# A change to a kernel

A Trainium2 kernel in raw Bass. Each change is traced through the code before it is run; then its result is given, and at the end why.

## The inputs

From the reference program:

~~~python
kernel_name = 'mk_adaln_d1_jaxref_r8_4675e3'
~~~

The reference program's inputs, by name, type and shape:

~~~text
L0_attn_x: float32 [16, 256, 128]
L0_attn_Wq: float32 [8, 128, 16]
L0_attn_bq: float32 [8, 16]
L0_attn_Wk: float32 [8, 128, 16]
L0_attn_bk: float32 [8, 16]
L0_attn_Wv: float32 [8, 128, 16]
L0_attn_bv: float32 [8, 16]
L0_attn_Wc2q: float32 [8, 16, 8]
L0_attn_bc2q: float32 [8, 8]
L0_attn_Wo: float32 [128, 128]
L0_attn_bo: float32 [128]
L0_attn_g1: float32 [128]
L0_attn_beta1: float32 [128]
L0_attn_g2: float32 [128]
L0_attn_beta2: float32 [128]
L0_attn_W1: float32 [128, 512]
L0_attn_b1: float32 [512]
L0_attn_Wm: float32 [512, 8]
L0_attn_bm: float32 [8]
L0_attn_Wqo: float32 [8, 512]
L0_attn_bqo: float32 [512]
L0_attn_W2: float32 [512, 128]
L0_attn_b2: float32 [128]
L0_ffn_W_exp: float32 [128, 512]
L0_ffn_b_exp: float32 [512]
L0_ffn_up_weights: float32 [9, 256, 2, 2]
L0_ffn_up_bias: float32 [512]
L0_ffn_down_weights: float32 [9, 256, 2, 2]
L0_ffn_W_con: float32 [512, 128]
L0_ffn_b_con: float32 [128]
L0_ffn_down_bias: float32 [128]
L0_c: float32 [16, 128]
L0_wmod: float32 [128, 768]
~~~

## The kernel

This version passes the check below. Parts that the changes do not touch are left out, as marked.

~~~python
from contextlib import ExitStack
import concourse.bass as bass
from concourse import mybir
F32 = mybir.dt.float32
F16 = mybir.dt.float16
I32 = mybir.dt.int32
BF16 = mybir.dt.bfloat16
ALU = mybir.AluOpType
ACT = mybir.ActivationFunctionType
AX = mybir.AxisListType
P = 128
B, S, D = 16, 256, 128
H, HD, NQ = 8, 16, 8
# ... lines 14 to 16 left out
TOK = PB * S
T = TOK // P
# ... lines 19 to 22 left out
HI, MID, LO = range(3)
# ... lines 24 to 31 left out
SUM_LEAST, SUM_MOST = 1e-20, 1e30
ROUND = 1.5 * 2.0 ** 23
# ... lines 34 to 41 stand in the diff
T_STEPS = ("T_z", "T_f0", "T_f1", "T_f2", "T_f3", "T_out")
PLAN = {
    "pe": ["A_q2+0 H0-1 H1-1 A_k+0", "A_k1+0", "P_o0-1 A_k2+0 H2-1 H3-1 A_v+0 P_o1-1 A_h+1", "P_at-1 T_z-2 A_qk+1", "P_u-1 T_f0-2", "T_f1-2", "T_f2-2 P_x1-1", "P_qm-1", "A_tk+1", "T_f3-2", "A_tq+1 T_out-2", "A_q+1", "P_qe-1 A_q1+1", "", "P_y-1", "", ""],
    "act": ["A_k1+0", "A_k2+0 E1-1 A_v+0", "A_h+1 P_at-1", "T_z-2", "", "T_f0-2 T_f1-2", "P_x1-1 A_hk+1", "A_hq+1 P_sin-1", "T_f2-2 T_f3-2 P_tanh-1", "A_hb+0", "A_q+1", "P_qe-1", "A_q1+1", "", "A_q2+1", "E0+0 A_k+1", ""],
# ... lines 46 to 49 left out
FINAL = {
    "pe": ["A_q2+0 H0-1 H1-1 A_k+0 H2-1 A_k1+0 P_o0-1", "H3-1 A_k2+0 P_o1-1", "P_at-1 T_z-2", "P_u-1", "", "T_f0-2 A_v+0 T_f1-2", "T_f2-2", "P_x1-1 P_qm-1", "", "T_f3-2", "", "P_qe-1 P_y-1", "T_out-2", "H0+0", "H1+0", "", "T_z-1", "H2+0 T_f0-1 P_o0/0 H3+0 T_f1-1 T_f2-1 P_o1/1 P_at/0 T_f3-1 P_u/0 P_at/1 P_u/1 T_out-1 P_x1/0 P_x1/1 P_qm/0 P_qm/1 P_qe/0 P_qe/1 P_y/0 P_y/1 T_z/0 T_f0/0 T_f1/0 T_f2/0 T_z/1 T_f0/1 T_f3/0 T_f1/1 T_f2/1 T_f3/1 T_out/0 T_out/1"],
    "act": ["A_k1+0 A_k2+0 E1-1", "P_at-1", "T_z-2", "A_hb+0", "", "T_f0-2 T_f1-2", "P_x1-1", "P_sin-1", "P_tanh-1 T_f2-2 P_qe-1 T_f3-2", "", "A_v+0", "", "", "", "", "", "", "E0+0 T_z-1 T_f0-1 E1+0 T_f1-1 T_f2-1 P_at/0 P_at/1 T_f3-1 P_x1/0 P_x1/1 P_sin/0 P_tanh/0 P_sin/1 P_tanh/1 P_qe/0 P_qe/1 T_z/0 T_f0/0 T_z/1 T_f1/0 T_f2/0 T_f0/1 T_f1/1 T_f2/1 T_f3/1 T_f3/0"],
    "dve": ["P_o0-1 P_o1-1", "", "", "P_u-1", "", "P_x1-1", "P_qm-1", "", "", "", "P_y-1", "", "", "P_v-1 P_x2-1", "T_out-2", "", "P_o0/0", "P_o1/1 P_u/0 P_u/1 P_x1/0 P_x1/1 T_out-1 P_qm/0 P_rr/0 P_qm/1 P_rr/1 P_tanh/0 P_tanh/1 P_y/0 P_y/1 P_v/0 P_v/1 P_x2/0 P_z/0 P_x2/1 P_z/1 T_out/0 T_out/1"],
# ... lines 54 to 66 stand in the diff
fid_mm sin_done tile_read cw_mm exp_done av_done o_ready
P_tO P_rec P_at P_tat P_atF P_umm P_s1 P_g1 P_r1 P_xh1 P_tx1 P_x1F P_qmm P_qm P_rr P_sin P_tanh P_cos P_qe
# ... lines 69 to 77 left out
def planned(engine, k, at, general=False):
# ... lines 79 to 94 left out
def build(nc, a, out):
    ctx = ExitStack()
    with ctx:
        def sb(name, shape, dt=F32):
            return ctx.enter_context(nc.sbuf_tensor(name, shape, dt))
        def pb(name, shape, dt=F32):
            return ctx.enter_context(nc.psum_tensor(name, shape, dt))
        s = {name: ctx.enter_context(nc.semaphore(name)) for name in SEMS}
        ident = sb("ident", [P, P])
# ... lines 104 to 106 left out
        wv = sb("wv", [P, P])
        wo = sb("wo", [P, P])
        wqk = sb("wqk", [P, P])
# ... lines 110 to 115 left out
        cols = sb("cols", [P, 16])
# ... lines 117 to 122 left out
        BQ, BK, BV, BO, G1, BETA1, B1, UPB, BQ_D, BK_D = 0, 1, 2, 3, 4, 5, 6, 10, 14, 15
# ... lines 124 to 126 left out
        hb_col = sb("hb_col", [P, 1])
# ... lines 128 to 138 left out
        qk = sb("qk", [P, 2, T, 64])
        sq = sb("sq", [P, 2, T, 64])
        n2 = sb("n2", [P, 64])
        n2c = sb("n2c", [P, 64])
        halves = sb("halves", [P, 64])
        slope = sb("slope", [P, 64])
# ... lines 145 to 158 left out
        rn = sb("rn", [P, 64])
        qn = sb("qn", [P, 2, T * H, NQ])
# ... lines 161 to 168 left out
        sines = sb("sines", [P, 2, 1024])
# ... lines 170 to 190 left out
        g_F = sb("g_F", [P, CH, TOK])
        o_T = sb("o_T", [P, T, D])
        score = [pb(f"score{i}", [P, 1024]) for i in range(2)]
        av = pb("av", [P, 512])
# ... lines 195 to 213 left out
        bias_parts = sb("bias_parts", [P, CH, CH])
        bias_sum = sb("bias_sum", [P, CH])
# ... lines 216 to 222 stand in the diff
        bcasts = xh1[:, 2, :]
        bcast1 = xh1[:, 3, :]
        sT = x2[:, 0, 0:B]
        wqT = x2[:, 1, :]
        wkT = x2[:, 2, :]
        blk = x2[:, 3, 0:64]
# ... lines 229 to 234 left out
        vec_rows = x2c[0:14, 3, :]
        vec_d = at_F[0:2, P:2 * P]
# ... lines 237 to 243 left out
        zero = sb("zero", [P, 1])
        idle = sb("idle", [P, 1])
        head_mask = sb("head_mask", [P, H])
        wc2q = sb("wc2q", [P, NQ])
# ... lines 248 to 254 stand in the diff
        def batches(h):
            return range(PB) if h is None else range(h, h + 1)
# ... lines 257 to 280 left out
        def first(n):
            return isinstance(n, int) and n == FIRST
        def stage_mats_of(op, mats, cols_of, stage, up, made):
            wide = [P, CH, 2, P // 2]
            column = cols_of[:, :, CH * stage:CH * stage + CH]
            if stage == (BLOCK_STAGES - 1 if up else 0):
                how = "p b (v k) -> p b v k" if up else "p b (k v) -> p b k v"
# ... lines 288 to 302 left out
        def general_pass(eng, pair, after=None):
# ... lines 304 to 312 left out
        def _(sp):
            def load(dst, src, sem="w_first"):
                sp.dma_start(dst, src).then_inc(s[sem], 16)
            def rest(dst, src):
                load(dst, src, "w_rest")
            def x_load(dst, sem, n, at):
                sp.dma_start(dst[:, :, :], x_d[at]).then_inc(s[sem], 16)
            x_load(x_a, "x_in", 0, 0)
            load(c_sb, a["L0_c"], "w_c")
# ... lines 322 to 341 stand in the diff
            rest(wm, a["L0_attn_Wm"].rearrange("(c k) q -> k c q", c=CH))
            rest(wqo[0:NQ, :], a["L0_attn_Wqo"])
# ... lines 344 to 346 left out
            sp.wait_ge(s["w_zero"], 1)
# ... lines 348 to 372 left out
            def keys_out(n, q):
                sp.wait_ge(s["k_ready"], 3 * n + 3)
                for i, piece in enumerate(K_BLOCKS):
                    sp.dma_start(ks[q][HD * i:HD * i + HD, :, :], k_parts[:, piece, :]).then_inc(s["ks_in"], 16)
            def queries_out(n, q):
                sp.wait_ge(s["q_ready"], 3 * n + 3)
                for i, piece in enumerate(Q_BLOCKS):
                    sp.dma_start(qs[q][HD * i:HD * i + HD, :, :], q_parts[:, piece, :]).then_inc(s["qs_in"], 16)
# ... lines 381 to 407 left out
            sp.wait_ge(s["pr_ev"], 2)
# ... lines 409 to 443 left out
        def _(pe):
            mm = nc.tensor.matmul
            def transposes(bank, tiles, eye=ident, first=0):
# ... lines 447 to 453 stand in the diff
                pe.wait_ge(s["w_mod"], 16)
                pe.wait_ge(s["pr_ev"], 1)
                for j, c in enumerate((1, 0, 4, 3)):
                    mm(score[1][:, B * j:B * j + B], wmod[:, D * c:D * c + D], sT, start=True, stop=True)
                for j, c in enumerate((2, 5)):
# ... lines 459 to 478 stand in the diff
                for c in range(CH):
                    last = nc.tensor.transpose(cp_[:, (NQ + 1) * c:(NQ + 1) * (c + 1)], wqo[:, P * c:P * c + P],
# ... lines 481 to 493 stand in the diff
            def fold_columns():
                pe.wait_ge(s["w_fold"], 16 * FOLD_LOADS)
                rows_n = BLOCK_STAGES * CH
                for base, tile, up in ((0, up_rows, True), (2 * rows_n, dn_rows, False)):
                    for r in range(2):
                        for c in range(2):
                            half, at = (c, r) if up else (r, c)
# ... lines 501 to 503 left out
                for i in range(4):
                    nc.tensor.transpose(cx_[:, 256 + 8 * i:264 + 8 * i],
                                        cross_rows.rearrange("p (i w) -> p w i", w=4)[:, i], ident[0:8, 0:8])
                for half in range(2):
# ... lines 508 to 514 stand in the diff
                                  wup[:, P * c:P * c + P].rearrange("p (k w) -> p w k", w=2)[:, half], ident[:, :],
                                  start=True, stop=True)
# ... lines 517 to 546 left out
            def chain_a(step, n, q):
# ... lines 548 to 552 left out
                elif step == "A_qk":
                    pe.wait_ge(s["h_ready"], n + 1)
                    if first(n):
                        pe.wait_ge(s["pr_ev"], 6)
# ... lines 557 to 559 left out
                elif step == "A_q":
                    if first(n):
                        pe.wait_ge(s["A_qk1"], 1)
                        pe.wait_ge(s["w_ident"], 8)
                    else:
                        pe.wait_ge(s["qf_ready"], n + 1)
                    mm(ca_[:, :], wq_d[:, :], h_F[q][:, :], start=True, stop=True).then_inc(s["A_qmm"], 1)
                elif step in ("A_q1", "A_q2"):
                    piece = HI if step == "A_q1" else MID
                    pe.wait_ge(s["q_ready"], 3 * n + 1 + piece)
                    mm(ca_[:, :], neg_eye[:, :], q_parts[:, piece, :], start=False, stop=True, skip_group_check=True)\
# ... lines 571 to 576 stand in the diff
                    pe.wait_ge(s["k_ready"], 3 * n + 1 + piece)
                    mm(ca_[:, :], neg_eye[:, :], k_parts[:, piece, :], start=False, stop=True, skip_group_check=True)\
# ... lines 579 to 591 stand in the diff
                    for g in range(2):
                        for t in range(T):
                            at = H * t + 4 * g
# ... lines 595 to 597 left out
                    last.then_inc(s[step], 1)
            def chain_p(step, n, q, h=None):
# ... lines 600 to 605 stand in the diff
                    else:
                        need(pe, s["P_v"], n)
# ... lines 608 to 645 left out
            def chain_t(step, n, q, h=None, alone=False):
                bank = bank_t(h)
                if step == "T_z":
# ... lines 649 to 651 left out
                    transposes(bank, [z[:, t, :] for t in tiles_in(h)], first=tiles_in(h)[0]).then_inc(sem("T_z", h), 1)
# ... lines 653 to 673 left out
            def norm_rows(n, m):
# ... lines 675 to 679 left out
                for u in range(2):
                    for k in range(2):
                        c = H * (2 * (m // 4) + k) + 2 * (m % 4) + u
                        at = S * u + P * k
# ... lines 684 to 697 left out
            def cosines(n, q, m):
                if m == 0:
                    pe.wait_ge(s["kfpad_in"], 64 * (n + 1))
                    pe.wait_ge(s["qf_ready"], n + 1)
# ... lines 702 to 710 left out
            def dots(n, q, m, general=False):
# ... lines 712 to 718 left out
                for u in range(2):
                    h = 2 * (m % 4) + u
                    for k in range(2):
                        at = 512 * u + S * k
# ... lines 723 to 732 left out
            def heads(n, q, w):
                b, g = w // 2, w % 2
                pe.wait_ge(s["exp_done"], TILES * n + 2 * w + 2)
# ... lines 736 to 742 stand in the diff
                for k in range(2):
                    for j in range(4):
                        last = mm(av[32 * j:32 * j + 32, S * g:S * g + S], v_T[q][:, 2 * b + k, 4 * g + j, :],
# ... lines 746 to 750 left out
            def body(n, q, at, general=False):
# ... lines 752 to 762 left out
                for k in range(2 * TILES):
# ... lines 764 to 766 left out
                        cosines(n, q, k)
                    else:
# ... lines 769 to 775 stand in the diff
                        else:
# ... lines 777 to 789 stand in the diff
            body(FIRST, 0, FIRST)
            body(1, 1, 1)
# ... lines 792 to 807 left out
            mm(av[0:1, 0:1], n_good[:, :], ones_col[:, :], start=True, stop=True).then_inc(s["flag_mm"], 1)
            general_pass(pe, general)
# ... lines 810 to 815 stand in the diff
            fn(kfpad[0][:, :, :].rearrange("p h t -> p (h t)"), zero[:, :].broadcast_to([P, H * TOK]), ACT.Copy)\
                .then_inc(s["zeroed"], 1)
            act.wait_ge(s["w_first"], 16 * FIRST_LOADS)
# ... lines 819 to 823 left out
            def chain_a(step, n, q):
                if step == "A_h":
                    if first(n):
                        act.wait_ge(s["pr_ev"], 2)
                    else:
                        act.wait_ge(s["modA_in"], 16 * n)
                    mod = mod_cols if first(n) else modA
                    act.wait_ge(s["A_tp"], n + 1)
                    for b in range(PB):
                        src = ca_[:, S * b:S * b + S]
                        last = fn(h_F[q][:, S * b:S * b + S], src, ACT.Identity, scale=mod[:, b, 0:1], bias=mod[:, b, 1:2])
                    last.then_inc(s["h_ready"], 1)
                elif step == "A_hb":
                    act.wait_ge(s["h_ready"], n + 1)
                    act.wait_ge(s["pr_bo"], 1)
                    need(act, s["P_umm"], n - 1)
# ... lines 840 to 845 stand in the diff
                    fn(q_parts[:, piece, :], ca_[:, :], ACT.Identity, bias=cols[:, BQ_D:BQ_D + 1]).then_inc(s["q_ready"], 1)
                elif step in ("A_k", "A_k1", "A_k2"):
                    piece = ("A_k", "A_k1", "A_k2").index(step)
                    if piece == HI:
                        need(act, s["ks_in"], 16 * BLOCKS * n)
                    act.wait_ge(s["A_kmm"], 3 * n + 1 + piece)
                    fn(k_parts[:, piece, :], ca_[:, :], ACT.Identity, bias=cols[:, BK_D:BK_D + 1]).then_inc(s["k_ready"], 1)
                elif step == "A_v":
                    act.wait_ge(s["A_vmm"], n + 1)
                    fn(v_T[q][:, :, :, 0:HD], ca_[:, :].rearrange("p (t h d) -> p t h d", t=T, h=H), ACT.Copy)\
                        .then_inc(s["v_ready"], 1)
                elif step in ("A_hk", "A_hq"):
                    side = int(step == "A_hk")
                    act.wait_ge(s["A_qn"], 2 * n + 2 - side)
                    fn(parts[:, side, :, slice(0, 4, 2) if side else slice(0, 2), :],
                       qn[:, side, :, :].unsqueeze(2).broadcast_to([P, T * H, 2, NQ]), ACT.Copy).then_inc(s["A_hi"], 1)
            def chain_h(step, n, q):
# ... lines 863 to 866 left out
                fn(o_F[:, b, :], av[:, :], ACT.Copy).then_inc(s["o_ready"], 1)
            def chain_p(step, n, q, h=None):
                if step == "P_at":
# ... lines 870 to 875 stand in the diff
                        .then_inc(sem("P_x1F", h), 1)
# ... lines 877 to 880 left out
                elif step == "P_tanh":
                    act.wait_ge(*due("P_qm", n + 1, h))
                    fn(qm_tanh[:, amps(h)], qm[:, amps(h)], ACT.Tanh).then_inc(sem("P_tanh", h), 1)
                elif step == "P_qe":
                    act.wait_ge(*due("P_tqe", n + 1, h))
# ... lines 886 to 891 stand in the diff
                        last = fn(h2_F[:, S * b:S * b + S], bank_t(h)[:, S * b:S * b + S], ACT.Identity,
# ... lines 893 to 899 left out
            def body(n, q, at, general=False):
# ... lines 901 to 912 left out
                for k in range(2 * TILES):
                    m = k % TILES
                    if k < TILES:
# ... lines 916 to 921 left out
                        fn(sines[:, m % 2, :], score[m % 2][:, :], ACT.Sin, scale=SIN_SCALE).then_inc(s["sin_done"], 1)
                    else:
                        act.wait_ge(s["tile_read"], 2 * TILES * n + TILES + m + 1)
# ... lines 925 to 935 stand in the diff
            body(FIRST, 0, FIRST)
# ... lines 937 to 954 left out
        def _(dve):
            v = nc.vector
            v.memset(zero[:, :], 0.0).then_inc(s["ones_ready"], 1)
# ... lines 958 to 964 left out
            for i in range(2):
                v.memset(v_T[i][:, :, :, HD:32], 1.0).then_inc(s["ones_ready"], 1)
            def taken(n_mm):
                dve.wait_ge(s["pr_mm"], n_mm)
            def scalars():
                taken(1)
                v.tensor_copy(sT, cp_[:, 0:B]).then_inc(s["pr_ev"], 1)
# ... lines 972 to 976 left out
                v.tensor_copy(mod_cols[:, :, 1], score[1][:, B:2 * B]).then_inc(s["pr_ev"], 1)
                taken(3)
                v.tensor_copy(cols[:, 0:14], av[:, 0:14]).then_inc(s["pr_ev"], 1)
                v.tensor_copy(x2[:, 1:3, :].rearrange("p a b -> p (a b)"), cx_[:, 0:256]).then_inc(s["pr_ev"], 1)
                dve.wait_ge(s["pr_ev"], 3)
                dve.wait_ge(s["w_mask"], 1)
                for dst, c in ((bcasts, BQ), (bcast1, BK)):
                    v.tensor_scalar(dst, ident[:, :], 0.0, cols[:, c:c + 1], ALU.mult, ALU.add)
                v.tensor_tensor(blk.rearrange("p (h q) -> p h q", h=H), wc2q[:, :].unsqueeze(1).broadcast_to([P, H, NQ]),
# ... lines 986 to 997 stand in the diff
                v.tensor_scalar(gate_s, gate, 0.0, 2.0, ALU.is_ge, ALU.mult)
# ... lines 999 to 1009 left out
            def rest_weights():
                for i in range(CH):
                    v.tensor_scalar(b1_cols[:, i, :], ident[:, :], 0.0, cols[:, B1 + i:B1 + i + 1], ALU.mult, ALU.add)
                taken(6)
                v.tensor_copy(w1T, cx_[:, :]).then_inc(s["pr_ev"], 1)
                taken(7)
                v.tensor_copy(wqoT.rearrange("p c q -> p (c q)"), cp_[:, 0:CH * (NQ + 1)]).then_inc(s["pr_ev"], 1)
            def products_out():
# ... lines 1018 to 1021 left out
                dve.wait_ge(s["w_rest"], 16 * REST_LOADS)
                v.tensor_tensor(wq2[:, :], cp_[0:NQ + 1, 128:128 + D], b2_rows, ALU.add).then_inc(s["pr_ev"], 1)
# ... lines 1024 to 1043 left out
            def fold_diagonals(side):
                dve.wait_ge(s["f_cross"], 5)
                v.tensor_tensor((up_diag[:, :, :], dn_diag)[side], ident[:, :].unsqueeze(1).broadcast_to([P, CH * CH, P]),
                                crossings[:, side, :].unsqueeze(2).broadcast_to([P, CH * CH, P]), ALU.mult)\
                    .then_inc(s[("f_updiag", "f_diag")[side]], 1)
            def fold(i):
# ... lines 1050 to 1057 left out
                v.tensor_tensor(bias_parts[:, :, :], crossings[:, 0, :].rearrange("p (r c) -> p r c", c=CH),
                                y_up[:, :, P].unsqueeze(1).broadcast_to([P, CH, CH]), ALU.mult).then_inc(s["f_updiag"], 1)
# ... lines 1060 to 1063 left out
                v.tensor_tensor(bup[:, :], bias_sum[:, :], cols[:, UPB:UPB + CH], ALU.add).then_inc(s["pr_done"], 1)
# ... lines 1065 to 1083 left out
            def normalise(c, tiles, outs, h=None):
                for t in tiles_in(h):
                    last = v.tensor_scalar(outs[:, t, :], tiles[t], agg[c][:, t, 0:1], rstd[c][:, t:t + 1],
                                           ALU.add, ALU.mult)
# ... lines 1088 to 1103 stand in the diff
                        .then_inc(s["A_n2"], 1)
                    dve.wait_ge(s["A_n2"], n + 1)
                    v.tensor_scalar(n2c[:, :], n2[:, :], TINY, None, ALU.max).then_inc(s["A_seed"], 1)
                    v.tensor_tensor(n2_least[:, :], n2_least[:, :], n2[:, :], ALU.min)
                    dve.wait_ge(s["A_seed"], 3 * n + 1)
                    v.tensor_scalar(rn[:, :].bitcast(I32), n2c[:, :].bitcast(I32), 1, None, ALU.logical_shift_right)\
                        .then_inc(s["A_seed"], 1)
# ... lines 1111 to 1116 stand in the diff
                    v.tensor_tensor(parts[:, side, :, slice(1, 4, 2) if side else slice(2, 4), :],
                                    qn[:, side, :, :].unsqueeze(2).broadcast_to([P, T * H, 2, NQ]),
                                    parts[:, side, :, 0:1, :].broadcast_to([P, T * H, 2, NQ]), ALU.subtract)\
                        .then_inc(s["A_lo"], 1)
                elif step == "A_tq":
                    dve.wait_ge(s["A_tq"], n + 1)
                    v.tensor_copy(qf[q][:, :, :].rearrange("p g t -> p (g t)"), ca16).then_inc(s["qf_ready"], 1)
                elif step == "A_tk":
                    dve.wait_ge(s["A_tk"], n + 1)
                    need(dve, s["kfpad_in"], 64 * n)
                    v.tensor_copy(kf[:, :, :].rearrange("p g t -> p (g t)"), ca16).then_inc(s["kf_ready"], 1)
# ... lines 1128 to 1239 left out
            def body(n, q, at, general=False):
# ... lines 1241 to 1249 left out
                if general:
                    v.tensor_tensor(norms[:, :], n2c[:, :], rn[:, :], ALU.mult).then_inc(s["G_norm"], 1)
                for k in range(2 * TILES):
# ... lines 1253 to 1262 left out
                    else:
                        dve.wait_ge(s["cw_mm"], TILES * n + m + 1)
                        v.scalar_tensor_tensor(prob[:, m, :], score[m % 2][:, :], 2.5, prob[:, m, :],
# ... lines 1266 to 1272 stand in the diff
                        elif step == "updiag":
                            fold_diagonals(0)
                        elif step == "dndiag":
                            fold_diagonals(1)
                        else:
# ... lines 1278 to 1290 stand in the diff
            body(1, 1, 1)
# ... lines 1292 to 1310 left out
            v.tensor_scalar(flag[:, :], av[0:1, 0:1], 96.0 * P - 0.5, None, ALU.is_lt).then_inc(s["flag_ready"], 1)
            general_pass(dve, general)
        @block.gpsimd
        def _(pool):
            g = nc.gpsimd
            g.memset(ident[:, :], 0.0).then_inc(s["w_ident"], 1)
            g.memset(ident16[:, :], 0.0).then_inc(s["w_ident"], 1)
            g.memset(head_mask[:, :], 1.0).then_inc(s["w_ident"], 1)
# ... lines 1319 to 1322 left out
            pool.wait_ge(s["w_ident"], 3)
            for eye in (ident, ident16):
                g.affine_select(out=eye[:, :], in_=eye[:, :], compare_op=ALU.not_equal, fill=1.0,
                                base=0, pattern=[[-1, P]], channel_multiplier=1).then_inc(s["w_ident"], 1)
            g.affine_select(out=head_mask[:, :], in_=head_mask[:, :], compare_op=ALU.is_ge, fill=0.0,
                            base=0, pattern=[[-HD, H]], channel_multiplier=1).then_inc(s["w_ident"], 1)
            pool.wait_ge(s["w_ident"], 6)
            g.affine_select(out=head_mask[:, :], in_=head_mask[:, :], compare_op=ALU.is_ge, fill=0.0,
                            base=HD - 1, pattern=[[HD, H]], channel_multiplier=-1).then_inc(s["w_mask"], 1)
            g.memset(b2_rows, 0.0).then_inc(s["w_zero"], 1)
            def stage_mats(i, up):
                if up:
                    if i == 0:
                        pool.wait_ge(s["f_mats"], 1)
                        pool.wait_ge(s["pr_mm"], 8)
# ... lines 1338 to 1380 left out
                g.tensor_tensor(halves[:, :], n2c[:, :], neg_half[:, :], ALU.mult).then_inc(s["A_rn"], 1)
# ... lines 1382 to 1384 left out
                    g.tensor_tensor(slope[:, :], rn[:, :], rn[:, :], ALU.mult).then_inc(s["A_rn"], 1)
                    pool.wait_ge(s["A_rn"], done + 4 * i + 2)
                    g.tensor_tensor(slope[:, :], slope[:, :], halves[:, :], ALU.mult).then_inc(s["A_rn"], 1)
                    pool.wait_ge(s["A_rn"], done + 4 * i + 3)
                    g.tensor_tensor(slope[:, :], slope[:, :], three_halves[:, :], ALU.add).then_inc(s["A_rn"], 1)
                    pool.wait_ge(s["A_rn"], done + 4 * i + 4)
                    g.tensor_tensor(rn[:, :], rn[:, :], slope[:, :], ALU.mult).then_inc(s["A_rn"], 1)
                pool.wait_ge(s["A_rn"], done + 13)
            def chain_a(step, n, q):
                if step == "A_stats":
                    moments("A", n, "A_sum", "A_agg", "A_rstd")
                elif step == "A_norm":
                    pool.wait_ge(s["A_rstd"], n + 1)
                    need(pool, s["A_tp"], n)
                    normalise("A", x_a, xh).then_inc(s["A_xh"], 1)
                elif step == "A_qk":
                    pool.wait_ge(s["A_qk1"], n + 1)
                    g.tensor_tensor(sq[:, :, :, :], qk[:, :, :, :], qk[:, :, :, :], ALU.mult).then_inc(s["A_qk2"], 1)
                elif step == "A_n2":
                    inverse_norms(n)
                    for side in (1, 0):
                        need(pool, s["A_lo"], 2 * n - side)
                        g.tensor_tensor(qn[:, side, :, :],
                                        qk[:, side, :, :].rearrange("p t (h q) -> p (t h) q", q=NQ),
                                        rn[:, 32 * side:32 * side + 32].unsqueeze(2).broadcast_to([P, 32, NQ]), ALU.mult)\
                            .then_inc(s["A_qn"], 1)
# ... lines 1411 to 1466 left out
            def body(n, q, at, general=False):
# ... lines 1468 to 1480 left out
                if at == PAIRS - 1:
                    steps(2 * TILES + 1)
            g.tensor_tensor(pair_eye[:, :], ident[:, 0:P // 2], ident[:, P // 2:P], ALU.add).then_inc(s["w_ident"], 1)
# ... lines 1484 to 1492 stand in the diff
            body(FIRST, 0, FIRST)
            body(1, 1, 1)
# ... lines 1495 to 1527 left out
~~~

## The check

Each version is built for the chip and then run in the instruction-level simulator with its race detector on. The run must end, and the outputs must be finite and agree with the reference within bounds. A version can fail by a data race, a semaphore race, a deadlock, NaN or inf, wrong values, a read of memory that it has not written, or a refusal by the build. The simulator fills memory that was never written with NaN and refuses most reads of bytes that still belong to an earlier tile. The race detector takes semaphore waits and drains, with what follows from them, as order. Queue order serves between TensorE's matmuls and transposes, except in the row-tile case below; on another engine it does not order a compute instruction's write after an earlier compute instruction's read, whatever the distance. It also counts as data races, when nothing orders them, two engines on one PSUM bank and 32-partition quadrant, reads included; two matmuls from different row tiles of one tiling mode into one bank and quadrant; and two Pool instructions in which different Q7 cores both read or both write the same 16 partitions, the cores being counted from each operand's start partition. A wait on an engine's compute instruction covers its earlier compute instructions. Most reads of SBUF or PSUM bytes last written under another tensor's name are refused, padding included.

## Change 1, to the kernel above

~~~diff
--- before.py
+++ after.py
@@ -34,8 +34,12 @@
 RSQRT_SEED = float(0x5F3759DF)
 A_STEPS = ("A_stats", "A_norm", "A_h", "A_hb", "A_qk", "A_n2", "A_hk", "A_lk", "A_tk", "A_hq", "A_lq", "A_tq",
            "A_q", "A_q1", "A_q2", "A_k", "A_k1", "A_k2", "A_v")
-FIRST_STEPS = ("A_stats", "A_norm", "A_h", "A_hb", "A_qk", "A_n2", "A_q", "A_q1", "A_q2", "A_k", "A_k1", "A_k2", "A_v",
-               "A_hk", "A_lk", "A_tk", "A_hq", "A_lq", "A_tq")
+FIRST_ORDER = {
+    "pe": "modulation weights A_h shared biases A_qk A_q A_q1 A_q2 A_tk A_tq A_k A_k1",
+    "act": "A_h A_q A_q1 A_q2 A_hk A_hq A_k A_k1",
+    "dve": "A_stats scalars A_qk A_n2 A_lk A_lq A_tk A_tq gates",
+    "pool": "A_stats A_norm zeros",
+}
 HEADS, HALVES = ("H0", "H1", "H2", "H3"), ("E0", "E1")
 P_STEPS = ("P_o0", "P_o1", "P_at", "P_u", "P_x1", "P_qm", "P_rr", "P_sin", "P_tanh", "P_qe",
            "P_y", "P_v", "P_x2", "P_z")
@@ -54,13 +58,13 @@
     "pool": ["", "", "", "P_u-1", "", "", "", "P_rr-1", "", "", "", "P_tanh-1", "P_y-1", "P_x2-1", "T_out-2", "P_z-1", "", "P_o1/1 P_o0/0 P_u/0 P_u/1 T_out-1 P_y/0 P_y/1 P_x2/0 P_x2/1 P_z/0 P_z/1"],
 }
 SETUP = {
-    "pe": {(0, 2): "columns", (0, 4): "up0", (0, 5): "up1", (0, 7): "up2", (0, 9): "up3", (0, 10): "up4 up5", (0, 11): "up6", (0, 12): "up7", (1, 4): "dn0", (1, 7): "dn1", (1, 8): "dn2 dn3", (1, 10): "dn4", (1, 12): "dn5 dn6", (1, 15): "dn7"},
-    "dve": {(0, 0): "products", (0, 2): "columns updiag", (0, 3): "up0", (0, 6): "up1", (0, 7): "up2", (0, 9): "up3 up4", (0, 10): "up5 up6", (0, 13): "up7", (0, 15): "dndiag"},
-    "act": {(1, 4): "dn0", (1, 6): "dn1 dn2", (1, 7): "dn3", (1, 9): "dn4", (1, 10): "dn5", (1, 12): "dn6 dn7"},
-    "pool": {(0, 1): "up0 up1", (0, 4): "up2", (0, 6): "up3 up4", (0, 10): "up5", (0, 11): "up6 dn0", (0, 15): "dn1", (1, 5): "dn2", (1, 7): "dn3", (1, 10): "dn4", (1, 11): "dn5", (1, 12): "dn6"},
+    "pe": {(0, 0): "A_k2 A_v", (0, 1): "turns", (0, 2): "products", (0, 4): "columns", (0, 6): "up0", (0, 7): "up1", (0, 9): "up2", (0, 11): "up3", (0, 12): "up4 up5", (0, 13): "up6", (0, 14): "up7", (1, 4): "dn0", (1, 7): "dn1", (1, 8): "dn2 dn3", (1, 10): "dn4", (1, 12): "dn5 dn6", (1, 15): "dn7"},
+    "dve": {(0, 1): "weights", (0, 2): "products", (0, 4): "columns updiag", (0, 5): "up0", (0, 8): "up1", (0, 9): "up2", (0, 11): "up3 up4", (0, 12): "up5 up6", (0, 15): "up7 dndiag"},
+    "act": {(0, 0): "A_k2 A_v", (0, 3): "A_hb", (1, 4): "dn0", (1, 6): "dn1 dn2", (1, 7): "dn3", (1, 9): "dn4", (1, 10): "dn5", (1, 12): "dn6 dn7"},
+    "pool": {(0, 3): "up0 up1", (0, 6): "up2", (0, 8): "up3 up4", (0, 12): "up5", (0, 13): "up6", (0, 14): "dn0", (1, 2): "dn1", (1, 5): "dn2", (1, 7): "dn3", (1, 10): "dn4", (1, 11): "dn5", (1, 12): "dn6"},
 }
 SEMS = """
-w_mod w_first w_rest w_zero w_ident w_mask ones_ready
+w_mod w_v w_first w_rest w_zero w_ident w_mask ones_ready
 x_in modA_in modP_in xp_in rows_in ks_in qs_in kfpad_in stored
 A_sum A_agg A_rstd A_xh A_tp h_ready A_qkmm A_qk1 A_qk2 A_n2 A_seed A_rn A_qn A_qmm q_ready A_kmm k_ready
 A_vmm v_ready A_hi A_lo A_tq A_tk qf_ready kf_ready
@@ -216,7 +220,7 @@
         wmod = prob[:, 0, 0:6 * D]
         w1 = o_F[:, 0, :]
         w1T = o_F[:, 1, :]
-        w2 = sines[:, 1, 0:512]
+        w2 = g_F[:, 0, :]
         b_blocks = at_F[0:CH, 0:P]
         c_sb = xh1[0:B, 0, :]
         c_silu = xh1[0:B, 1, :]
@@ -248,7 +252,7 @@
         x_d = a["L0_attn_x"].rearrange("b s d -> (b s) d").rearrange("(n t p) d -> n p t d", t=T, p=P)
         out_d = out.rearrange("b s d -> (b s) d").rearrange("(n t p) d -> n p t d", t=T, p=P)
         block = ctx.enter_context(nc.Block())
-        FIRST_LOADS, REST_LOADS, FOLD_LOADS = 14, 11, 7
+        FIRST_LOADS, REST_LOADS, FOLD_LOADS = 13, 11, 7
         FIRST = 0
         def tiles_in(h):
             return range(T) if h is None else range(2 * h, 2 * h + 2)
@@ -322,20 +326,10 @@
             load(wmod, a["L0_wmod"], "w_mod")
             for w, name in ((wq, "L0_attn_Wq"), (wk, "L0_attn_Wk")):
                 load(w[:, :].rearrange("f (h d) -> f h d", h=H), a[name].rearrange("h f d -> f h d"))
-            vecs = [("L0_attn_bq", "h d -> (h d)"), ("L0_attn_bk", "h d -> (h d)"), ("L0_attn_bv", "h d -> (h d)"),
-                    ("L0_attn_bo", None), ("L0_attn_g1", None), ("L0_attn_beta1", None),
-                    ("L0_attn_b1", None), ("L0_ffn_up_bias", None)]
-            at = 0
-            for name, how in vecs:
-                v = a[name].rearrange(how) if how else a[name]
-                v = v.rearrange("(r n) -> r n", n=P)
-                load(vec_rows[at:at + v.shape[0], :], v)
-                at += v.shape[0]
-            assert at == 14
+            load(wc2q[:, :], a["L0_attn_Wc2q"].rearrange("h d q -> (h d) q"))
             load(wo[:, :], a["L0_attn_Wo"])
-            load(wc2q[:, :], a["L0_attn_Wc2q"].rearrange("h d q -> (h d) q"))
             load(bc2q_row, a["L0_attn_bc2q"].rearrange("h q -> (h q)").partition_broadcast(P))
-            load(wv[:, :].rearrange("f (h d) -> f h d", h=H), a["L0_attn_Wv"].rearrange("h f d -> f h d"))
+            load(wv[:, :].rearrange("f (h d) -> f h d", h=H), a["L0_attn_Wv"].rearrange("h f d -> f h d"), "w_v")
             for j, name in enumerate(("L0_attn_g2", "L0_attn_beta2", "L0_ffn_b_con", "L0_ffn_down_bias")):
                 rest(vec16[:, j, :], a[name].partition_broadcast(B))
             rest(w1, a["L0_attn_W1"])
@@ -447,7 +441,7 @@
                 for t, tile in enumerate(tiles, first):
                     last = nc.tensor.transpose(bank[:, P * t:P * t + P], tile, eye[:, :])
                 return last
-            def first_products():
+            def modulation():
                 pe.wait_ge(s["w_ident"], 4)
                 pe.wait_ge(s["pr_silu"], 1)
                 nc.tensor.transpose(cp_[:, 0:B], c_silu, ident[0:B, 0:B]).then_inc(s["pr_mm"], 1)
@@ -459,20 +453,20 @@
                     last = mm(score[1][0:B, 512 + D * j:512 + D * j + D], sT, wmod[:, D * c:D * c + D],
                               start=True, stop=True)
                 last.then_inc(s["pr_mm"], 1)
+            def weight_transposes():
                 pe.wait_ge(s["w_first"], 16 * FIRST_LOADS)
                 transposes(cx_, [wq[:, :], wk[:, :]])
                 nc.tensor.transpose(av[:, 0:14], vec_rows, ident[0:14, 0:14]).then_inc(s["pr_mm"], 1)
-                pe.wait_ge(s["pr_ev"], 3)
-                mm(score[0][:, 512:513], wo[:, :], cols[:, BV:BV + 1], start=True, stop=True)\
-                        .then_inc(s["pr_mm"], 1)
-                chain_a("A_h", 0, 0)
+            def shared_products():
                 pe.wait_ge(s["pr_ev"], 5)
+                mm(score[0][:, 0:64], wqT, blk, start=True, stop=True)
+                mm(score[0][:, 64:128], wkT, blk, start=True, stop=True).then_inc(s["pr_mm"], 1)
+            def bias_products():
                 pe.wait_ge(s["pr_silu"], 2)
-                nc.tensor.transpose(av[:, BQ_D:BK_D + 1], vec_d, ident[0:2, 0:2])
-                mm(score[0][:, 0:64], wqT, blk, start=True, stop=True)
-                mm(score[0][:, 64:128], wkT, blk, start=True, stop=True)
-                mm(score[0][:, 128:192], bcasts, blk, start=True, stop=True)
-                mm(score[0][:, 192:256], bcast1, blk, start=True, stop=True).then_inc(s["pr_mm"], 1)
+                mm(score[0][:, 512:576], bcasts, blk, start=True, stop=True)
+                mm(score[0][:, 576:640], bcast1, blk, start=True, stop=True)
+                mm(score[0][:, 640:641], wo[:, :], cols[:, BV:BV + 1], start=True, stop=True)
+                nc.tensor.transpose(av[:, BQ_D:BK_D + 1], vec_d, ident[0:2, 0:2]).then_inc(s["pr_mm"], 1)
             def rest_transposes():
                 pe.wait_ge(s["w_rest"], 16 * REST_LOADS)
                 transposes(cx_, [w1[:, P * c:P * c + P] for c in range(CH)]).then_inc(s["pr_mm"], 1)
@@ -481,13 +475,13 @@
                                                ident[0:NQ + 1, 0:NQ + 1])
                 last.then_inc(s["pr_mm"], 1)
             def rest_products():
-                pe.wait_ge(s["pr_ev"], 7)
+                pe.wait_ge(s["pr_ev"], 8)
                 for c in range(CH):
                     mm(av[:, 0:NQ], w1T[:, P * c:P * c + P], wm[:, c, :], start=c == 0, stop=c == CH - 1)
                 for c in range(CH):
                     last = mm(av[:, NQ:2 * NQ], b1_cols[:, c, :], wm[:, c, :], start=c == 0, stop=c == CH - 1)
                 last.then_inc(s["pr_mm"], 1)
-                pe.wait_ge(s["pr_ev"], 8)
+                pe.wait_ge(s["pr_ev"], 9)
                 for c in range(CH):
                     last = mm(cp_[0:NQ + 1, 128:128 + D], wqoT[:, c, :], w2[:, D * c:D * c + D], start=c == 0, stop=c == CH - 1)
                 last.then_inc(s["pr_mm"], 1)
@@ -508,7 +502,7 @@
                     last = mm(cx_[64 * half:64 * half + 64, 288:288 + CH],
                               b_blocks.rearrange("c (k w) -> c w k", w=2)[:, half], ident[0:CH, 0:CH], start=True, stop=True)
                 last.then_inc(s["f_cols"], 1)
-                pe.wait_ge(s["pr_ev"], 9)
+                pe.wait_ge(s["pr_ev"], 10)
                 for c in range(CH):
                     for half in range(2):
                         last = mm(cp_[64 * half:64 * half + 64, P * c:P * c + P],
@@ -571,6 +565,7 @@
                         .then_inc(s["A_qmm"], 1)
                 elif step == "A_k":
                     pe.wait_ge(s["q_ready"], 3 * n + 3)
+                    pe.wait_ge(s["qf_ready"], n + 1)
                     mm(ca_[:, :], wk_d[:, :], h_F[q][:, :], start=True, stop=True).then_inc(s["A_kmm"], 1)
                 elif step in ("A_k1", "A_k2"):
                     piece = HI if step == "A_k1" else MID
@@ -579,13 +574,15 @@
                         .then_inc(s["A_kmm"], 1)
                 elif step == "A_v":
                     pe.wait_ge(s["k_ready"], 3 * n + 3)
+                    if first(n):
+                        pe.wait_ge(s["w_v"], 16)
                     for t in range(T):
                         last = mm(ca_[:, P * t:P * t + P], h_F[q][:, P * t:P * t + P], wv[:, :], start=True, stop=True)
                     last.then_inc(s["A_vmm"], 1)
                 elif step in ("A_tk", "A_tq"):
                     side = step == "A_tk"
                     if first(n):
-                        pe.wait_ge(s["v_ready"], 1)
+                        pe.wait_ge(s["q_ready"], 3)
                     if not side:
                         pe.wait_ge(s["kf_ready"], n + 1)
                     pe.wait_ge(s["A_lo"], 2 * n + 2 - side)
@@ -600,6 +597,8 @@
                 bank = bank_p(h)
                 if step in ("P_o0", "P_o1"):
                     b = step == "P_o1"
+                    if first(n) and not b:
+                        pe.wait_ge(s["pr_done"], 1)
                     pe.wait_ge(s["o_ready"], PB * n + b + 1)
                     if b and h is None:
                         pe.wait_ge(s["P_at"], PB * n + 1)
@@ -736,7 +735,9 @@
                 if w == 0:
                     need(pe, s["T_g"], CH * (n + 1 - 2))
                     pe.wait_ge(s["v_ready"], n + 1)
-                    if not first(n):
+                    if first(n):
+                        pe.wait_ge(s["pr_ev"], 10)
+                    else:
                         pe.wait_ge(s["f_z"], BLOCK_STAGES + 1)
                 if g == 0:
                     need(pe, s["o_ready"], PB * n + b)
@@ -769,7 +770,13 @@
                         dots(n, q, k - TILES, general)
                     steps(k + 1)
                     for step in setup("pe", n, k):
-                        if step == "columns":
+                        if step[0] == "A":
+                            chain_a(step, FIRST, 0)
+                        elif step == "turns":
+                            rest_transposes()
+                        elif step == "products":
+                            rest_products()
+                        elif step == "columns":
                             fold_columns()
                         elif step[0] == "u":
                             fold_up(int(step[2:]))
@@ -777,13 +784,16 @@
                             fold_dn(int(step[2:]))
                 if at == PAIRS - 1:
                     steps(2 * TILES + 1)
-            first_products()
-            for step in FIRST_STEPS:
-                if step == "A_q1":
-                    rest_transposes()
-                if step == "A_tk":
-                    rest_products()
-                if step != "A_h":
+            for step in FIRST_ORDER["pe"].split():
+                if step == "modulation":
+                    modulation()
+                elif step == "weights":
+                    weight_transposes()
+                elif step == "shared":
+                    shared_products()
+                elif step == "biases":
+                    bias_products()
+                else:
                     chain_a(step, 0, 0)
             for step in early("pe"):
                 chain_a(step, 1, 1)
@@ -810,6 +820,16 @@
         @block.scalar
         def _(act):
             fn = nc.scalar.activation
+            vecs = [("L0_attn_bq", "h d -> (h d)"), ("L0_attn_bk", "h d -> (h d)"), ("L0_attn_bv", "h d -> (h d)"),
+                    ("L0_attn_bo", None), ("L0_attn_g1", None), ("L0_attn_beta1", None),
+                    ("L0_attn_b1", None), ("L0_ffn_up_bias", None)]
+            at = 0
+            for name, how in vecs:
+                v = a[name].rearrange(how) if how else a[name]
+                v = v.rearrange("(r n) -> r n", n=P)
+                act.dma_start(vec_rows[at:at + v.shape[0], :], v).then_inc(s["w_first"], 16)
+                at += v.shape[0]
+            assert at == 14
             act.wait_ge(s["ones_ready"], 1)
             act.wait_ge(s["w_c"], 16)
             fn(c_silu, c_sb, ACT.Silu).then_inc(s["pr_silu"], 1)
@@ -840,6 +860,8 @@
                     fn(hb_F[q][:, :], h_F[q][:, :], ACT.Identity, bias=hb_col[:, :]).then_inc(s["hb_ready"], 1)
                 elif step in ("A_q", "A_q1", "A_q2"):
                     piece = ("A_q", "A_q1", "A_q2").index(step)
+                    if first(n) and piece == HI:
+                        act.wait_ge(s["pr_ev"], 7)
                     if piece == HI:
                         need(act, s["qs_in"], 16 * BLOCKS * n)
                     act.wait_ge(s["A_qmm"], 3 * n + 1 + piece)
@@ -870,6 +892,8 @@
                     act.wait_ge(*due("P_tat", n + 1, h))
                     fn(at_F[:, toks(h)], bank_p(h)[:, toks(h)], ACT.Copy).then_inc(sem("P_atF", h), 1)
                 elif step == "P_x1":
+                    if h == 0:
+                        fn(idle[:, :], zero[:, :], ACT.Silu)
                     act.wait_ge(*due("P_tx1", n + 1, h))
                     fn(x1_F[:, toks(h)], bank_p(h)[:, toks(h)], ACT.Identity,
                        scale=cols[:, G1:G1 + 1], bias=cols[:, BETA1:BETA1 + 1])\
@@ -886,6 +910,8 @@
                     fn(qe_F[:, toks(h)], bank_p(h)[0:NQ + 1, toks(h)], ACT.Copy).then_inc(sem("P_qeF", h), 1)
             def chain_t(step, n, q, h=None, alone=False):
                 if step == "T_z":
+                    if h == 0:
+                        fn(idle[:, :], zero[:, :], ACT.Gelu)
                     act.wait_ge(s["modP_in"], 16 * (n + 1))
                     act.wait_ge(*due("T_z", n + 1, h))
                     for b in batches(h):
@@ -925,11 +951,14 @@
                         fn(prob[:, m, :], prob[:, m, :], ACT.Exp, scale=0.05).then_inc(s["exp_done"], 1)
                     steps(k + 1)
                     for step in setup("act", n, k):
+                        if step[0] == "A":
+                            chain_a(step, FIRST, 0)
+                            continue
                         act.wait_ge(s["f_dn"], int(step[2:]) + 1)
                         fn(wdn[:, :, :].rearrange("p c d -> p (c d)"), av[:, :], ACT.Copy).then_inc(s["f_z"], 1)
                 if at == PAIRS - 1:
                     steps(2 * TILES + 1)
-            for step in FIRST_STEPS:
+            for step in FIRST_ORDER["act"].split():
                 chain_a(step, 0, 0)
             for step in early("act"):
                 chain_a(step, 1, 1)
@@ -986,12 +1015,12 @@
                                 head_mask[:, :].unsqueeze(2).broadcast_to([P, H, NQ]), ALU.mult)\
                     .then_inc(s["pr_ev"], 1)
                 taken(4)
-                v.tensor_tensor(hb_col[:, :], score[0][:, 512:513], cols[:, BO:BO + 1], ALU.add).then_inc(s["pr_bo"], 1)
+                v.tensor_copy(wqk[:, :], score[0][:, 0:P]).then_inc(s["pr_ev"], 1)
                 taken(5)
+                v.tensor_tensor(hb_col[:, :], score[0][:, 640:641], cols[:, BO:BO + 1], ALU.add).then_inc(s["pr_bo"], 1)
                 v.tensor_copy(cols[:, BQ_D:BK_D + 1], av[:, BQ_D:BK_D + 1])
-                v.tensor_copy(wqk[:, :], score[0][:, 0:P])
                 v.tensor_tensor(bqk_row[:, :].rearrange("p (s c) -> p s c", s=2),
-                                score[0][:, P:2 * P].rearrange("p (s c) -> p s c", s=2),
+                                score[0][:, 512:512 + P].rearrange("p (s c) -> p s c", s=2),
                                 bc2q_row.unsqueeze(1).broadcast_to([P, 2, 64]), ALU.add).then_inc(s["pr_ev"], 1)
             def gates():
                 dve.wait_ge(s["w_rest"], 16 * REST_LOADS)
@@ -1088,16 +1117,39 @@
                 return last
             def tiles_of(x):
                 return [x[:, P * t:P * t + P] for t in range(T)]
+            def first_norms():
+                dve.wait_ge(s["A_seed"], 3)
+                v.tensor_scalar(halves[:, :], n2c[:, :], -0.5, None, ALU.mult).then_inc(s["A_rn"], 1)
+                for i in range(3):
+                    if i:
+                        dve.wait_ge(s["A_rn"], 4 * i + 1)
+                    v.tensor_tensor(slope[:, :], rn[:, :], rn[:, :], ALU.mult).then_inc(s["A_rn"], 1)
+                    dve.wait_ge(s["A_rn"], 4 * i + 2)
+                    v.tensor_tensor(slope[:, :], slope[:, :], halves[:, :], ALU.mult).then_inc(s["A_rn"], 1)
+                    dve.wait_ge(s["A_rn"], 4 * i + 3)
+                    v.tensor_scalar(slope[:, :], slope[:, :], 1.5, None, ALU.add).then_inc(s["A_rn"], 1)
+                    dve.wait_ge(s["A_rn"], 4 * i + 4)
+                    v.tensor_tensor(rn[:, :], rn[:, :], slope[:, :], ALU.mult).then_inc(s["A_rn"], 1)
+                dve.wait_ge(s["A_rn"], 13)
+                for side in (1, 0):
+                    v.tensor_tensor(qn[:, side, :, :], qk[:, side, :, :].rearrange("p t (h q) -> p (t h) q", q=NQ),
+                                    rn[:, 32 * side:32 * side + 32].unsqueeze(2).broadcast_to([P, 32, NQ]), ALU.mult)\
+                        .then_inc(s["A_qn"], 1)
             def chain_a(step, n, q):
                 if step == "A_stats":
                     dve.wait_ge(s["x_in"], 16 * (n + 1))
                     stats("A", [x_a[:, t, :] for t in range(T)], "A_sum")
                 elif step == "A_qk":
                     dve.wait_ge(s["A_qkmm"], n + 1)
+                    if first(n):
+                        dve.wait_ge(s["pr_ev"], 7)
                     need(dve, s["A_qn"], 2 * n)
                     v.tensor_tensor(qk[:, :, :, :], ca_[:, :].rearrange("p (t s c) -> p s t c", t=T, s=2),
                                     bqk_row[:, :].rearrange("p (s c) -> p s c", s=2).unsqueeze(2)
                                     .broadcast_to([P, 2, T, 64]), ALU.add).then_inc(s["A_qk1"], 1)
+                    if first(n):
+                        dve.wait_ge(s["A_qk1"], 1)
+                        v.tensor_tensor(sq[:, :, :, :], qk[:, :, :, :], qk[:, :, :, :], ALU.mult).then_inc(s["A_qk2"], 1)
                 elif step == "A_n2":
                     dve.wait_ge(s["A_qk2"], n + 1)
                     v.tensor_reduce(n2[:, :], sq[:, :, :, :].rearrange("p s t (h q) -> p (s t h) q", q=NQ), AX.X, ALU.add)\
@@ -1111,6 +1163,8 @@
                     dve.wait_ge(s["A_seed"], 3 * n + 2)
                     v.tensor_scalar(rn[:, :].bitcast(I32), rn[:, :].bitcast(I32), -1.0, RSQRT_SEED, ALU.mult, ALU.add)\
                         .then_inc(s["A_seed"], 1)
+                    if first(n):
+                        first_norms()
                 elif step in ("A_lk", "A_lq"):
                     side = int(step == "A_lk")
                     dve.wait_ge(s["A_hi"], 2 * n + 2 - side)
@@ -1266,7 +1320,9 @@
                                                ALU.mult, ALU.add).then_inc(s["tile_read"], 1)
                     steps(k + 1)
                     for step in setup("dve", n, k):
-                        if step == "products":
+                        if step == "weights":
+                            rest_weights()
+                        elif step == "products":
                             products_out()
                         elif step == "columns":
                             fold_columns()
@@ -1278,13 +1334,13 @@
                             fold(int(step[2:]))
                 if at == PAIRS - 1:
                     steps(2 * TILES + 1)
-            for step in FIRST_STEPS:
-                chain_a(step, 0, 0)
-                if step == "A_norm":
+            for step in FIRST_ORDER["dve"].split():
+                if step == "scalars":
                     scalars()
-                if step == "A_n2":
-                    rest_weights()
+                elif step == "gates":
                     gates()
+                else:
+                    chain_a(step, 0, 0)
             for step in early("dve"):
                 chain_a(step, 1, 1)
             body(FIRST, 0, FIRST)
@@ -1484,9 +1540,10 @@
             pool.wait_ge(s["w_ident"], 7)
             g.tensor_scalar(neg_eye[:, :], ident[:, :], -1.0, 0.0, ALU.mult, ALU.add).then_inc(s["w_ident"], 1)
             pool.wait_ge(s["w_zero"], 1)
-            for step in FIRST_STEPS:
-                chain_a(step, 0, 0)
-                if step == "A_norm":
+            for step in FIRST_ORDER["pool"].split():
+                if step != "zeros":
+                    chain_a(step, 0, 0)
+                else:
                     g.memset(kfpad[1][:, :, :].rearrange("p h t -> p (h t)"), 0.0).then_inc(s["zeroed"], 1)
             for step in early("pool"):
                 chain_a(step, 1, 1)
~~~

### Trace

**Step 1. The hunks in order.**
- `FIRST_ORDER` replaces `FIRST_STEPS` with one list per engine.
- `SETUP` shifts the up-fold, and moves A_k2, A_v, A_hb, "turns", "weights" and "products" into body 0.
- `SEMS` gains `w_v`; `w2` moves from `sines[:,1]` to `g_F[:,0,:]`; `FIRST_LOADS` goes from 14 to 13.
- Sync: the vector loads go to the Activation queue, wc2q moves earlier, and wv signals `w_v`.
- PE: `first_products` is split in three; the bias products go to score[0] columns 512 to 640; `pr_ev` thresholds rise by one.
- PE: A_k waits for `qf_ready`, A_v for `w_v`, A_tk/A_tq for `q_ready`, P_o0 for `pr_done`, and H0 for `pr_ev` 10.
- Act: eight DMAs, a `pr_ev` 7 wait, idle Silu/Gelu activations for h == 0, and A steps in setup.
- DVE: wqk and biases are evacuated separately, `first_norms` is added, the first `sq` moves there, and gates run last.
- Pool: only stats, norm and the zero memset remain for the first pair.

**Step 2. Load counts.** Sync puts wq, wk, wc2q, wo and bc2q on `w_first`: 5. Act adds eight vectors: 13 in all. Every waiter asks for 16*13 = 208, the full total, so partial completions cannot fill it. PE's A_v reads wv after `pe.wait_ge(s["w_v"], 16)`; later pairs follow on the same queue. The counts agree.

**Step 3. `pr_mm` and `pr_ev`.** `pr_mm`: silu transpose 1, modulation 2, weights 3, shared 4, biases 5, w1 6, wqo 7, wm products 8, wq2 9. DVE's `taken(4)` reads score[0][:,0:128] and `taken(5)` reads 640 and 512 to 639, which matches. `pr_ev`: sT 1, mod 2, cols 3, x2 4, blk 5, wqk 6, bqk_row 7, w1T 8, wqoT 9, wq2 10. PE's A_qk still waits for 6 and needs only wqk. bqk_row is read on DVE after `dve.wait_ge(s["pr_ev"], 7)`, and act reads BQ_D after its own wait for 7. rest_products uses 8 and 9, and columns uses 10. Every number lands on its producer.

**Step 4. Bank conflict at the split?** PE may write bias products while DVE copies `score[0][:, 0:P]`. A score tile is 1024 fp32, two banks, and columns 512 upward are the second. No group there accumulates, so clearing `has_written` over the bank harms nothing (the Trainium skill, PSUM page: bits are cleared, not data). `av[:,14:16]` is written after PE passed `pr_ev` 5, later than DVE's read of av at 3.

**Step 5. ca_ ownership in the new order.** A_qk is read by DVE (`A_qk1`), and A_q waits for it. A_q..A_q2 end at `q_ready` 3, which A_tk now waits for. kf_ready frees ca16 for A_tq. A_k waits for `qf_ready` 1. A_k1 waits for k_ready 1 and A_k2 for 2, and A_v waits for 3. Could A_h of pair 1 break into the open A_k sum? A_h+1 sits in slot 2, run by `steps(2)` at k=1, after setup (0,0). Act has the same order. `early` is left out; the printed PE and act plans have no +2 entries for it to hoist.

**Step 6. DVE `first_norms`.** A_seed reaches 3 before it. A_rn: halves give 1, and three trips of 4 give 13. Trip 0 waits for 2, 3, 4; trip 1 for 5, 6, 7, 8; the last for 9 to 12; then 13. Each read after a write has its wait, and slope is rewritten only after the rn product that read it (5, 9). Pool's pair 1 starts at 13. Are mixed increments a semaphore race? Pool needs DVE's later seeds, on an instruction that covers the older DVE ones. For pair 1 DVE rewrites rn after `need(dve, s["A_qn"], 2 * n)` = 2, covering its own qn reads. Pool's `sq` write waits for A_qk1 = 2, after DVE's first reduction. Ordered.

**Step 7. Act and PE in body 0: deadlock?** Act runs Sin(0), then A_k2. PE does cosines(0), then A_k2 with k_ready 2 already given by act's A_k1. cosines(0) waits for `kfpad_in` 64. If sync placed keys_out (k_ready 3) before the first kfpad transfers, a cycle would close; those sync lines are left out. The steady plan has A_k1 and A_k2 inside the pair's own body, beside its cosines, so a shared order would have kfpad first.

**Step 8. Fold shift.** DVE's up0 at (0,5) waits for PE's up0 at (0,6), the old one-slot offset. At the other end, DVE's up3 up4 at (0,11) needs PE's up4 at (0,12). PE's dots m=4 reuse score[0], read by DVE at m=2, which is done. DVE's up6 at 12 needs PE at 13, whose m=5 needs DVE's m=3, also done. up7 is PE 14, DVE 15. PE's P_o0 waits for pr_done, which DVE gives in body 0. Pool's up0 waits for pr_mm 8, from PE (0,2), before its own (0,3). No cycle in the printed lines.

**Step 9. Aliases now live in body 0.** `sines[:,1]` is written by Sin at k=1, before products at (0,2), so w2 had to leave. g_F is [P, CH, 512], wide enough; T steps of pair 0 fill it from body 2. w1 and w1T in o_F are read before pair 0's heads, in body 1. H0 waits for `pr_ev` 10 before writing av. Where b1_cols and wqoT live is left out.

**Step 10. gates moved to the end.** It formerly preceded A_lk, so kf_ready covered it for PE. Now `qf_ready` precedes it. PE wrote modulation rows in score[1][0:B, 512:], and cosines(1) rewrites score[1]. Does gates read PSUM? It begins with `v.tensor_scalar(gate_s, gate, 0.0, 2.0, ...)`; the definition of `gate` is left out, as are five lines after `taken(1)` in `scalars` where a copy could stand. If it is an SBUF copy, this is safe; if it is a PSUM view, it is a race. The printed lines establish neither.

**Step 11. Small additions.** The Silu and Gelu on `zero` write `idle` only in the halved tail, with waits on downstream engines between them. act's A_hb at (0,3) has pr_bo long before, and P_u of pair 0 comes in body 1.

**Step 12. Weighing.** No printed line fails. The riskiest new access is the rewriting of rn, qn and sq around the engine handover, closed by `need(dve, s["A_qn"], 2 * n)` and pool's A_qk1 wait. Remaining doubts are the `gate` source (a race) and the sync order (a deadlock), both unseen. The forecast is a pass.

Verdict before the run: it passes the check (chance of passing: 66 in 100).

### Result

The version passed the check.

## Why change 1 passed

A near version failed with a data race:

~~~text
PsumBankConflict: PSUM bank conflict (core 0): PE WRITE(chainP) and the earlier DVE READ(chainP) both use PSUM bank 6, partitions 0-31, and nothing orders them: the earlier instruction is DVE instruction #133 and engine PE is only synchronized with DVE instructions through #131.
Prior Instruction I-4976 : DVE TensorCopy out=[dt.float32@wup_set:[[512, 128], [1, 512]]] in=[dt.float32@chainP_set:[[512, 128], [1, 512]]] 
[cut]
~~~

From that version to this one:

~~~diff
--- before.py
+++ after.py
@@ -221,5 +221,5 @@
         w1 = o_F[:, 0, :]
         w1T = o_F[:, 1, :]
-        w2 = sines[:, 1, 0:512]
+        w2 = g_F[:, 0, :]
         b_blocks = at_F[0:CH, 0:P]
         c_sb = xh1[0:B, 0, :]
@@ -598,4 +598,6 @@
                 if step in ("P_o0", "P_o1"):
                     b = step == "P_o1"
+                    if first(n) and not b:
+                        pe.wait_ge(s["pr_done"], 1)
                     pe.wait_ge(s["o_ready"], PB * n + b + 1)
                     if b and h is None:
@@ -891,4 +893,6 @@
                     fn(at_F[:, toks(h)], bank_p(h)[:, toks(h)], ACT.Copy).then_inc(sem("P_atF", h), 1)
                 elif step == "P_x1":
+                    if h == 0:
+                        fn(idle[:, :], zero[:, :], ACT.Silu)
                     act.wait_ge(*due("P_tx1", n + 1, h))
                     fn(x1_F[:, toks(h)], bank_p(h)[:, toks(h)], ACT.Identity,
@@ -907,4 +911,6 @@
             def chain_t(step, n, q, h=None, alone=False):
                 if step == "T_z":
+                    if h == 0:
+                        fn(idle[:, :], zero[:, :], ACT.Gelu)
                     act.wait_ge(s["modP_in"], 16 * (n + 1))
                     act.wait_ge(*due("T_z", n + 1, h))
~~~

The tightest place is the PSUM tensor `chainP`, which the up fold of body 0 shares with the P chain. The near version's message names a DVE `TensorCopy` that reads `chainP_set` into `wup_set`, `[512, 128]` by `[1, 512]`, and a later PE write of `chainP` in bank 6. PE was synchronized with DVE only through #131, and the copy is #133. The copy is the evacuation of the folded up weights; the PE write is likely the first transpose of P_o0 for the first pair.

This change moves the fold later: DVE's `up7` goes from slot 13 to slot 15 of body 0, beside `dndiag`. The waits that P_o0 had, `o_ready` (counted up by the Activation engine) and `need(pe, s["P_v"], n)`, do not cover that last copy.

The passing version adds `if first(n) and not b: pe.wait_ge(s["pr_done"], 1)`. The other lines that differ move `w2` and add two idle activations; none of them adds a wait of PE on DVE. DVE raises `pr_done` on the `bup` addition in `fold`. A wait on an engine's compute instruction covers its earlier compute instructions, so the wait covers the copy if the copy stands before that addition; the lines just before it are left out, but the clean run agrees. The rule is the check's: two engines on one bank and 32-partition quadrant must be ordered, reads included. The PSUM page says the same of the chip.

The trace in hindsight. The forecast was right. The deciding line is listed in step 1 and then only brushed in step 8: "PE's P_o0 waits for pr_done, which DVE gives in body 0." It is weighed there as a deadlock, never as the guard of the P bank.

Step 12 calls the rewriting of rn, qn and sq the riskiest new access; the near run puts the risk at PE's write of `chainP` after DVE's copy into `wup_set`, by its place the one in `up7`, closed by the `pr_done` wait.

Step 1 miscounts one hunk: `first_products` is split in four, not three (`modulation`, `weight_transposes`, `shared_products`, `bias_products`). It also lists "products" as moved into body 0, though DVE's was already there at (0, 0) and only goes to (0, 2). Neither slip touches the verdict.

Steps 7 and 10 left the order of the sync queue and the source of `gate` open, on left-out lines. The pass settles both for the simulator: no deadlock and no race there. Step 9's doubt about b1_cols and wqoT is settled likewise. The counts recomputed in steps 2, 3 and 6 (13 loads, `pr_ev` to 10, `A_rn` to 13) hold.

To carry over. When setup work that uses a PSUM bank is moved later in a body, check that the waits ahead of the next chain's write to that bank cover the last read of it, since a semaphore from another engine need not cover that read.
